# A change to a kernel

A Trainium2 kernel in raw Bass. Each change is traced through the code before it is run; then its result is given, and at the end why.

## The inputs

From the reference program:

~~~python
kernel_name = 'mk_prb_d2_jaxref_r8_92b0a2'
~~~

The reference program's inputs, by name, type and shape:

~~~text
L0_attn_x: float32 [1, 2048, 128]
L0_attn_norm_weight: float32 [128]
L0_attn_Wk: float32 [64, 128]
L0_attn_Wv: float32 [128, 128]
L0_attn_Wq: float32 [64, 128]
L0_attn_eta: float32 [64]
L0_attn_Wout: float32 [128, 128]
L0_ffn_w_gate: float32 [128, 16]
L0_ffn_w_noise: float32 [128, 16]
L0_ffn_W1: float32 [16, 128, 256]
L0_ffn_b1: float32 [16, 256]
L0_ffn_W2: float32 [16, 256, 128]
L0_ffn_b2: float32 [16, 128]
L1_attn_wq: float32 [1, 128, 128]
L1_attn_wk: float32 [1, 128, 128]
L1_attn_wv: float32 [1, 128, 128]
L1_attn_wo: float32 [128, 128]
L1_ffn_w1_w: float32 [512, 128]
L1_ffn_w1_s: float32 [512]
L1_ffn_w2_w: float32 [512, 128]
L1_ffn_w2_s: float32 [512]
L1_ffn_h1_w: float32 [512, 512]
L1_ffn_h1_s: float32 [512]
L1_ffn_h2_w: float32 [512, 512]
L1_ffn_h2_s: float32 [512]
L1_ffn_w3_w: float32 [128, 512]
L1_ffn_w3_s: float32 [128]
~~~

## The kernel

This version passes the check below. Parts that the changes do not touch are left out, as marked.

~~~python
from contextlib import ExitStack
import numpy as np
import concourse.bass as bass
from concourse import mybir
ALU = mybir.AluOpType
ACT = mybir.ActivationFunctionType
AX = mybir.AxisListType
F32 = mybir.dt.float32
I32 = mybir.dt.int32
P = 128
T, D = 2048, 128
NT = T // P
F = 64
HALF = 16
S = T // HALF
L = 2 * HALF
W = S - 1
SH = S // 2 + 1
N = float(F * D)
BANK = 512
EPS_LN, EPS_RMS, ETA_MIN = 1e-5, 1e-6, 1e-6
EXPERT = 1
EH = 256
HID = 512
TOLERANCE = 2.0 ** -8
HT4 = HID // P
ROT = 64
ZC = 256
C_ID, C_CAUSAL, C_ONES, C_END = 0, 128, 256, 384
RW = L + 2
R_N, R_0, R_CD, R_D, R_G, R_T, R_Q, R_B, R_R, R_E, R_X = range(L, L + 11)
R_Z = R_R + (R_R - R_D)
R_END = R_Z + 1
SCAN = R_X - R_N + 1
def shape_constants():
    c = np.zeros((P, C_END), np.float32)
    i = np.arange(P)
    c[:, C_ID:C_ID + P] = np.eye(P)
    c[:, C_CAUSAL:C_CAUSAL + P] = np.where(i[None, :] > i[:, None], -1e30, 0.0)
    c[:, C_ONES:C_ONES + P] = 1.0
    return c
class Order:
    def __init__(self, engine, semaphore):
        self.engine, self.semaphore, self.n, self.offset = engine, semaphore, 0, 0
    def did(self, instruction):
        instruction.then_inc(self.semaphore, 1)
        self.n += 1
        return self.n
    def need(self, n):
        self.engine.wait_ge(self.semaphore, n + self.offset)
def program(nc, a, out):
    with ExitStack() as ctx:
        def sb(name, shape, dt=F32):
            return ctx.enter_context(nc.sbuf_tensor(name, shape, dt))
        def sem(name):
            return ctx.enter_context(nc.semaphore(name))
        x = sb("x", [P, NT, D])
        xn = sb("xn", [P, NT, D])
        xT = sb("xT", [P, T])
# ... lines 60 to 67 left out
        etac = sb("etac", [P, 1])
# ... lines 69 to 78 left out
        at = [0]
        def take(n):
            at[0] += n
            return arena[:, at[0] - n:at[0]]
        wturn, wswap, wskip, wvT2, wo, WVO, s3 = (take(P) for _ in range(7))
        w1T, w2T, w3T = (take(HID) for _ in range(3))
        w3T = w3T.rearrange("p (m e) -> p m e", m=HT4)
        s1, s2, sh1, sh2, s1h, s12 = (take(HT4) for _ in range(6))
        a_tab = at[0]
        HT = take(2 * T).rearrange("p (h t) -> p h t", h=2)
        cosT, sinT = arena[:, a_tab:a_tab + T], arena[:, a_tab + T:a_tab + 2 * T]
        a_blocks = at[0]
        KU = take(SH * 2 * L).rearrange("p (c t i) -> p c t i", c=SH, t=2)
        UX = take(SH * (HALF + 1)).rearrange("p (c j) -> p c j", c=SH)
        VT = take(T + HALF)
        VX = take(S * (HALF + 1)).rearrange("p (s j) -> p s j", s=S)
        xrT = take(T)
        MOE = xrT
        KE = take(SH * HALF)
        QT, QE = (take(T // 2) for _ in range(2))
        XR = arena[:, at[0]:at[0] + T].rearrange("p (n d) -> p n d", n=NT)
        Gf = take((HALF + 1) * S)
        G = Gf.rearrange("p (j s) -> p j s", j=HALF + 1)
        CC = take(6 * (L + 1) * L)[0:W].rearrange("p (q j t) -> p q j t", q=6, j=L + 1)
        GG = take(L * L)[0:W].rearrange("p (j t) -> p j t", j=L)
        VC = take(L * L)[0:W].rearrange("p (j l) -> p j l", j=L)
        tmpA, tmpB = (Gf[0:W, L * L * i:L * L * (i + 1)].rearrange("p (j t) -> p j t", j=L) for i in range(2))
        tmpC, tmpD = (xrT[0:W, L * L * i:L * L * (i + 1)].rearrange("p (j t) -> p j t", j=L) for i in range(2))
        STf = take(R_END * RW)[0:W]
        ST = STf.rearrange("p (r t) -> p r t", t=RW)
        lane = take(12 * L)[0:W].rearrange("p (r t) -> p r t", t=L)
        VB, MM, KD, FD, M2, MR, MZ, DVS, VJJ, SB, T0, T1 = range(12)
        SG = take(L * SCAN)[0:W].rearrange("p (j k) -> p j k", k=SCAN)
        WS = take(L * SCAN)[0:W].rearrange("p (j k) -> p j k", k=SCAN)
        HG = take((L + 1) * 3)[0:W].rearrange("p (j k) -> p j k", k=3)
        S3 = take(L * 3)[0:W].rearrange("p (j k) -> p j k", k=3)
        SQ = take(L)[0:W]
# ... lines 116 to 119 left out
        wts, c0, c1 = take(L)[0:W], take(HALF)[0:W], take(L)[0:W]
        U32, UW, WM = (take(F)[0:L] for _ in range(3))
        VW, WSUM = (take(D)[0:L] for _ in range(2))
        MW = take(D)
# ... lines 124 to 130 left out
        KF = OJf[0:F, 0:T]
        MS, MQ, DIAG = OJf[0:F, 2 * T:2 * T + D], OJf[0:F, 2 * T + D:2 * T + 2 * D], OJf[:, 2 * T + 2 * D:2 * T + 3 * D]
        MT = OJf[:, 2 * T + 3 * D:2 * T + 3 * D + F]
# ... lines 134 to 137 left out
        def second(n):
            b_at[0] += n
            return arena[:, b_at[0] - n:b_at[0]]
# ... lines 141 to 145 left out
        PT = [second(T), xn[:, :, :].rearrange("p n d -> p (n d)")]
        assert b_at[0] <= at[0] <= 45000, (b_at, at)
        TH = [hB[:, 3, ZC * i:ZC * (i + 1)] for i in range(3)]
        ZG = hB[:, 3, 3 * ZC:4 * ZC]
        TURN = [hB[:, c, 0:2 * BANK].rearrange("p (k t) -> p k t", k=2) for c in range(2)]
        mxs, nbs, rsum, rinv = (lnt[:, i, :] for i in range(2, 6))
        PS = ctx.enter_context(nc.psum_tensor("PS", [P, 8, BANK], F32))
# ... lines 153 to 158 left out
        xr_ready, xn_ready, set_once = sem("xr_ready"), sem("xn_ready"), sem("set_once")
        xrt_done, xrt_act, xrt_dve = sem("xrt_done"), sem("xrt_act"), sem("xrt_dve")
        k_done, v_done, kphi_act, vt_ready, vx_ready = sem("k_done"), sem("v_done"), sem("kphi_act"), sem("vt_ready"), sem("vx_ready")
        eta_set, k_ready, ku_ready, ku_act = sem("eta_set"), sem("k_ready"), sem("ku_ready"), sem("ku_act")
        vgram_done, vgram_act, gram_done, gram_act, gram_dve, lanes_done, lanes_act = (
            sem(n) for n in ("vgram_done", "vgram_act", "gram_done", "gram_act", "gram_dve", "lanes_done", "lanes_act"))
        xnt_done, xnt_act, eh_done, eh_act, eo_done, eo_act = (sem(n) for n in ("xnt_done", "xnt_act", "eh_done", "eh_act", "eo_done", "eo_act"))
        q_done, qphi_act, q_ready, xres_ready = sem("q_done"), sem("qphi_act"), sem("q_ready"), sem("xres_ready")
# ... lines 167 to 191 left out
        def bank(b, rows=P, cols=BANK):
            return PS[0:rows, b, 0:cols]
        def groups_of(t):
            before = sum((u + 4) // 4 for u in range(t))
            return [(before + k, c, min(4, t + 1 - c)) for k, c in enumerate(range(0, t + 1, 4))]
        NU = HT4 * T // ZC
        counts = [3] * 8 + [2] * 4 + [0] * 5
        GATE_TILE = [list(range(sum(counts[:t]), sum(counts[:t + 1]))) for t in range(NT + 1)]
        GATE_BANK = [(6, 3, 2)[k] for n in counts for k in range(n)]
        GATE_AFTER = [max([w for w in range(u) if GATE_BANK[w] == GATE_BANK[u]], default=None) for u in range(NU)]
        assert len(GATE_BANK) == NU
        V_RUNS = [(b, s0, min(26, S - s0)) for b, s0 in zip((7, 2, 3, 5, 6), range(0, S, 26))]
        KU_RUNS = [(4, 0, 0, 15), (7, 1, 1, 15), (0, 0, 30, 9), (1, 1, 31, 9), (2, 0, 48, 8), (3, 1, 49, 8)]
        K2 = BANK // HALF
        BLOCKS = [(slice(0, HALF), slice(0, L)), (slice(HALF, L), slice(HALF, L))]
        LANE_RUNS = [(0, 5, 0), (5, 5, 0), (10, 5, 0), (15, 2, 0), (17, 5, 1), (22, 5, 1), (27, 5, 1), (32, 1, 1)]
        block = ctx.enter_context(nc.Block())
        x_dram = a["L0_attn_x"].rearrange("b (n p) d -> p (b n) d", p=P)
        out_dram = out.rearrange("b (n p) d -> p (b n) d", p=P)
        @block.sync
        def _(sp):
            for c in range(4):
                sp.dma_start(x[:, 4 * c:4 * c + 4, :], x_dram[:, 4 * c:4 * c + 4, :]).then_inc(x_in[c], 16)
            sp.dma_start(normw[:], a["L0_attn_norm_weight"].rearrange("(d o) -> d o", o=1)).then_inc(early_in, 16)
            sp.dma_start(etac[0:F, :], a["L0_attn_eta"].rearrange("(d o) -> d o", o=1)).then_inc(eta_in, 16)
            sp.dma_start(etac[F:P, :], a["L0_attn_eta"].rearrange("(d o) -> d o", o=1)).then_inc(eta_in, 16)
            sp.dma_start(w1e[:], a["L0_ffn_W1"][EXPERT]).then_inc(moe_in, 16)
            sp.dma_start(w2e[:], a["L0_ffn_W2"][EXPERT].rearrange("(k p) o -> p k o", p=P)).then_inc(moe_in, 16)
# ... lines 220 to 237 left out
        def general_path(engine, run):
            engine.wait_ge(flag_set, 1)
            agreed = engine.value_load(flag[0:1, 0:1], min_val=0, max_val=1)
            with engine.If(agreed == 0):
                run()
        @block.tensor
        def _(pe):
# ... lines 245 to 262 left out
            for ch in range(4):
                mm(bank(ch), wvT[:, :], xrT[:, ch * BANK:(ch + 1) * BANK], start=True, stop=True).then_inc(v_done, 1)
            pe.wait_ge(late_in, 32)
            pe.wait_ge(vt_ready, 2)
            for hf in range(2):
                for b in range(2):
                    ch = 2 * hf + b
                    i = mm(PS[64 * hf:64 * hf + F, b, :], wqT[:, :], xrT[:, ch * BANK:(ch + 1) * BANK], start=True, stop=True)
            i.then_inc(q_done, 1)
            pe.wait_ge(set_once, 6)
            def values_gram(r):
                b, s0, cnt = V_RUNS[r]
                pe.wait_ge(vt_ready, min((s0 + cnt) * HALF // BANK, 3) + 1)
                pe.wait_ge(vx_ready, (s0 + cnt - 1) * HALF // BANK + 1)
                if r >= 1:
                    pe.wait_ge(vt_ready, 4)
                if r >= 3:
                    pe.wait_ge(k_ready, 2)
                for s in range(s0, s0 + cnt):
                    i = mm(PS[0:L, b, (s - s0) * (HALF + 1):(s - s0 + 1) * (HALF + 1)], VT[:, HALF * s:HALF * s + L], VX[:, s, :], start=True, stop=True)
                i.then_inc(vgram_done, 1)
            def keys_gram(r):
                b, hf, c0, pairs = KU_RUNS[r]
                h0 = F * hf
                pe.wait_ge(ku_ready, 2 if r < 2 else 4)
                pe.wait_ge(ku_act, 2 if r < 2 else 4)
                if r == 1:
                    pe.wait_ge(vgram_act, 1)
                if r in (2, 3):
                    pe.wait_ge(qphi_act, 2)
                if r in (4, 5):
                    pe.wait_ge(vgram_act, r - 2)
                for p in range(pairs):
                    c = c0 + 2 * p
                    i = mm(PS[:, b, p * 2 * (HALF + 1):(p + 1) * 2 * (HALF + 1)], KU[h0:h0 + F, c:c + 2, :, :].rearrange("p c t i -> p (c t i)"),
                           UX[h0:h0 + F, c:c + 2, :].rearrange("p c j -> p (c j)"), start=True, stop=True)
                i.then_inc(gram_done, 1)
            values_gram(0)
            values_gram(1)
            values_gram(2)
            keys_gram(0)
            values_gram(3)
            values_gram(4)
            for r in range(1, 6):
                keys_gram(r)
            pe.wait_ge(vgram_act, 5)
            pe.wait_ge(gram_act, 6)
            pe.wait_ge(gram_dve, 6)
            for b, (r0, cnt, behind) in enumerate(LANE_RUNS):
                for r in range(r0, r0 + cnt):
                    j = (HALF if r == 0 else r - 1) if not behind else r - 1 - HALF
                    i = tr(PS[0:W, b, (r - r0) * 3 * L:(r - r0 + 1) * 3 * L], G[0:3 * L, j, behind:behind + W], ident[0:3 * L, 0:3 * L])
                i.then_inc(lanes_done, 1)
            pe.wait_ge(xn_ready, NT)
            for n in range(NT):
                if n % 4 == 0:
                    pe.wait_ge(lanes_act, n // 4 + 1)
# ... lines 320 to 324 left out
            mm(PS[0:L, 7, F:F + D], VT[:, T - L:T], woutT[:, :], start=True, stop=True)
            mm(PS[0:L, 7, F + D:F + 2 * D], ones[:, 0:L], woutT[:, :], start=True, stop=True).then_inc(last_done, 1)
            pe.wait_ge(moe_in, 64)
            pe.wait_ge(xnt_act, 4)
            pe.wait_ge(last_act, 3)
            for h in range(2):
                for ch in range(4):
                    mm(bank((4, 0)[h] + ch), w1e[:, h * P:(h + 1) * P], xT[:, ch * BANK:(ch + 1) * BANK], start=True, stop=True).then_inc(eh_done, 1)
            pe.wait_ge(eh_act, 8)
            for n in range(NT):
# ... lines 335 to 339 left out
            pe.wait_ge(eh_act, 4)
            mm(PS[0:L, 4, 0:1], lane[:, MM, :], con[0:W, C_ID + W - 1:C_ID + W], start=True, stop=True).then_inc(neg_done, 1)
            pe.wait_ge(small_in, 16 * 13)
            mm(PS[:, 7, 0:D], wvT2, wo, start=True, stop=True).then_inc(wvo_done, 1)
            pe.wait_ge(wts_ready, 1)
            mm(PS[0:L, 5, 0:1], wts, con[0:W, C_ID + W - 1:C_ID + W], start=True, stop=True).then_inc(wcol_done, 1)
            pe.wait_ge(c0_ready, 1)
            mm(PS[0:W - 1, 6, 0:HALF], con[0:W, C_ID + 1:C_ID + W], c0, start=True, stop=True).then_inc(shift_done, 1)
            pe.wait_ge(uw_ready, 2)
            pe.wait_ge(wvo_act, 1)
            mm(PS[0:F, 7, 0:D], UW, VW, start=True, stop=False)
            mm(PS[0:F, 7, 0:D], WM, WSUM, start=False, stop=True).then_inc(mw_done, 1)
            pe.wait_ge(agree_ready, 1)
            mm(PS[0:1, 4, 1:2], agree[0:W - 1, :], con[0:W - 1, C_ONES:C_ONES + 1], start=True, stop=True).then_inc(count_done, 1)
            def general():
                with pe.Fori(0, T) as t:
                    pe.wait_ge(state_ready, t + 1)
                    pe.wait_ge(token_ready, t + 1)
                    mm(PS[:, 0, 0:1], MS, kt, start=True, stop=True)
                    mm(PS[:, 1, 0:D], ones, DIAG, start=True, stop=True).then_inc(pred_done, 1)
                    pe.wait_ge(d2_ready, t + 1)
                    mm(PS[:, 2, 0:1], ones, d2, start=True, stop=True).then_inc(ss_done, 1)
                    pe.wait_ge(rows_ready, t + 1)
                    mm(PS[:, 3, 0:1], ones[0:F, :], rs, start=True, stop=True).then_inc(sum_done, 1)
                    pe.wait_ge(sq_rows_ready, t + 1)
                    mm(PS[:, 3, 1:2], ones[0:F, :], r2, start=True, stop=True).then_inc(sq_done, 1)
                pe.wait_ge(state_ready, T + 1)
                tr(PS[:, 0, 0:F], MS, con[0:F, C_ID:C_ID + F]).then_inc(gmt_done, 1)
                pe.wait_ge(gmt_act, 1)
                mm(PS[0:F, 7, 0:D], MT, woutT[:, :], start=True, stop=True).then_inc(gmw_done, 1)
                pe.wait_ge(gmw_act, 2)
            pe.wait_ge(mw_act, 2)
            general_path(pe, general)
            pe.wait_ge(q_ready, 1)
            pe.wait_ge(eo_act, 4)
            for n in range(NT):
# ... lines 376 to 379 left out
            def normed(c):
                b = 4 * (c % 2)
                pe.wait_ge(xn2_act, 2 * c + 2)
                pe.wait_ge(xn2_dve, 2 * c + 2)
                if c >= 2:
                    pe.wait_ge(xt2_act, c - 1)
                for n in range(4 * c, 4 * c + 4):
                    i = tr(PS[:, b, (n % 4) * P:(n % 4 + 1) * P], xn[:, n, :], ident)
                i.then_inc(xt2_done, 1)
            def projected(c):
                b = 4 * (c % 2)
                xc = xT[:, c * BANK:(c + 1) * BANK]
                pe.wait_ge(xt2_act, c + 1)
                if c >= 2:
                    pe.wait_ge(rope_dve, 2 * c - 2)
                    pe.wait_ge(skip_act, 2 * c - 2)
                mm(bank(b + 2), wturn, xc, start=True, stop=True).then_inc(turn_done, 1)
                mm(bank(b + 3), wswap, xc, start=True, stop=True).then_inc(turn_done, 1)
                mm(bank(b + 1), wskip, xc, start=True, stop=True).then_inc(skip_done, 1)
            def values(c):
                b = (0, 4, 1, 5)[c]
                pe.wait_ge(*((xt2_act, c + 3) if c < 2 else (skip_act, 2 * c + 2)))
                for n in range(4 * c, 4 * c + 4):
                    i = mm(PS[:, b, (n % 4) * P:(n % 4 + 1) * P], xT[:, n * P:(n + 1) * P], WVO, start=True, stop=True)
                i.then_inc(v1_done, 1)
# ... lines 405 to 414 left out
            def gated(u):
                m, c = u % HT4, u // HT4
                if GATE_AFTER[u] is not None:
                    pe.wait_ge(hA_ready, GATE_AFTER[u] + 1)
                for k, w in enumerate((w1T, w2T)):
                    i = mm(PS[:, GATE_BANK[u], k * ZC:(k + 1) * ZC], w[:, m * P:(m + 1) * P], xT[:, c * ZC:(c + 1) * ZC], start=True, stop=True)
                i.then_inc(z_done, 1)
            def scores(t):
# ... lines 423 to 428 left out
                for k, (gi, c, cnt) in enumerate(groups_of(t)):
                    if k == len(before) and k:
                        pe.wait_ge(hA_ready, max([u for u in range(NU) if GATE_BANK[u] == k], default=-1) + 1)
                    if k < len(before):
                        pe.wait_ge(p_ready, before[k][0] + 1)
# ... lines 434 to 437 left out
                    i.then_inc(s_done, 1)
            def turn_round(t, gi, c, cnt):
                pe.wait_ge(p_ready, gi + 1)
                if gi >= 2:
                    (pe.wait_ge(pt_act, gi // 2) if gi % 2 == 0 else pe.wait_ge(pt_dve, gi // 2))
                for b in range(c, c + cnt):
                    i = tr(PS[:, 4 + gi % 2, (b - c) * P:(b - c + 1) * P], Pr[t % 2][:, b * P:(b + 1) * P], ident)
                i.then_inc(pt_done, 1)
            def weighted(t, gi, c, cnt):
                if gi % 2 == 0:
                    pe.wait_ge(pt_act, gi // 2 + 1)
                else:
                    pe.wait_ge(pt_dve, gi // 2 + 1)
                if c == 0 and t:
                    pe.wait_ge(pv_read, t)
                for b in range(c, c + cnt):
                    i = mm(PS[:, 7, (t % 4) * D:(t % 4 + 1) * D], PT[t % 2][:, b * P:(b + 1) * P], V1[:, b, :], start=(b == 0), stop=(b == t))
                if c + cnt > t:
                    i.then_inc(pv_done, 1)
# ... lines 457 to 501 left out
        def _(act):
# ... lines 503 to 511 left out
            for b in range(2):
                act.wait_ge(xrt_done, b + 1)
                f(xrT[:, b * BANK:(b + 1) * BANK], bank(b), ACT.Copy, scale=normw[:, 0:1]).then_inc(xrt_act, 1)
            for h, (c0, c1) in enumerate(((0, BANK), (BANK, SH * HALF))):
                act.wait_ge(k_done, h + 1)
                n = o.did(f(KE[:, c0:c1], PS[:, 4:7, :].rearrange("p b c -> p (b c)")[:, c0:c1], ACT.Relu, scale=-1.0))
                o.need(n)
                f(KE[:, c0:c1], KE[:, c0:c1], ACT.Exp, scale=-1.0).then_inc(kphi_act, 1)
            zq = PS[:, 0:2, :].rearrange("p b c -> p (b c)")
            act.wait_ge(q_done, 1)
            f(QT, zq, ACT.Relu).then_inc(qphi_act, 1)
            n = o.did(f(QE, zq, ACT.Relu, scale=-1.0))
            o.need(n)
            for h, (c0, c1, d0) in enumerate(((0, K2, 0), (K2, SH, K2 - 1))):
                act.wait_ge(k_ready, h + 1)
                if h == 0:
                    act.wait_ge(eta_set, 1)
                f(KU[:, c0:c1, 1, 0:HALF], KU[:, c0:c1, 0, 0:HALF], ACT.Copy, scale=etac[:, 0:1]).then_inc(ku_act, 1)
                f(KU[:, d0:c1 - 1, 1, HALF:L], KU[:, d0 + 1:c1, 0, 0:HALF], ACT.Copy, scale=etac[:, 0:1]).then_inc(ku_act, 1)
            f(QE, QE, ACT.Exp, scale=-1.0).then_inc(qphi_act, 1)
            def values_gram(r):
                b, s0, cnt = V_RUNS[r]
                act.wait_ge(vgram_done, r + 1)
                f(G[2 * L:3 * L, :, s0:s0 + cnt].rearrange("p j s -> p s j"), PS[0:L, b, 0:cnt * (HALF + 1)].rearrange("p (s j) -> p s j", s=cnt),
                  ACT.Copy).then_inc(vgram_act, 1)
            def keys_gram(r):
                b, hf, c0, pairs = KU_RUNS[r]
                s0 = c0 + hf * (S - SH)
                act.wait_ge(gram_done, r + 1)
                f(G[0:2 * L, :, s0:s0 + 2 * pairs:2].rearrange("p j s -> p s j"),
                  PS[0:2 * L, b, 0:pairs * 2 * (HALF + 1)].rearrange("p (s e j) -> p s e j", s=pairs, e=2)[:, :, 0, :], ACT.Copy).then_inc(gram_act, 1)
            act.wait_ge(xrt_done, 4)
            values_gram(0)
            values_gram(1)
            values_gram(2)
            keys_gram(0)
            values_gram(3)
            values_gram(4)
            for r in range(1, 6):
                keys_gram(r)
            for b, (r0, cnt, behind) in enumerate(LANE_RUNS):
                act.wait_ge(lanes_done, b + 1)
                src = PS[0:W, b, 0:cnt * 3 * L].rearrange("p (j q t) -> p q j t", q=3, t=L)
                if behind:
                    i = f(CC[:, 0:3, r0:r0 + cnt, HALF:L], src[:, :, :, 0:HALF], ACT.Copy)
                else:
                    i = f(CC[:, 0:3, r0:r0 + cnt, :], src, ACT.Copy)
                i.then_inc(lanes_act, 1)
            for ch in range(4):
                act.wait_ge(xnt_done, ch + 1)
                f(xT[:, ch * BANK:(ch + 1) * BANK], bank(ch), ACT.Copy).then_inc(xnt_act, 1)
            act.wait_ge(last_done, 1)
            f(U32, PS[0:L, 7, 0:F], ACT.Copy).then_inc(last_act, 1)
            f(VW, PS[0:L, 7, F:F + D], ACT.Copy).then_inc(last_act, 1)
            f(WSUM, PS[0:L, 7, F + D:F + 2 * D], ACT.Copy).then_inc(last_act, 1)
            act.wait_ge(moe_in, 64)
            for h in range(2):
                for ch in range(4):
                    act.wait_ge(eh_done, 4 * h + ch + 1)
                    f(HT[:, h, ch * BANK:(ch + 1) * BANK], bank((4, 0)[h] + ch), ACT.Relu, bias=b1e[:, h:h + 1]).then_inc(eh_act, 1)
            act.wait_ge(neg_done, 1)
            f(negm, PS[0:L, 4, 0:1], ACT.Copy, scale=-1.0).then_inc(neg_act, 1)
            act.wait_ge(b_ready, 1)
            f(lane[:, SB, :], lane[:, T0, :], ACT.Sqrt).then_inc(sb_ready, 1)
            act.wait_ge(set_once, 6)
            for j in range(L):
                if 20 <= j < 24:
                    ch = j - 20
                    act.wait_ge(eo_done, ch + 1)
                    f(MOE[:, ch * BANK:(ch + 1) * BANK], bank(ch), ACT.Copy).then_inc(eo_act, 1)
                act.wait_ge(ssq_ready, j + 1)
                f(SG[:, j, 2:11].rearrange("p (g k) -> p g k", k=3)[:, :, 0:2], SQ[:, j:j + 1].unsqueeze(2).broadcast_to([W, 3, 2]),
                  ACT.Sqrt).then_inc(sigma_ready, 1)
                act.wait_ge(w_ready, j + 1)
                f(HG[:, j + 1, 1:3], WS[:, j, SCAN - 1:SCAN].broadcast_to([W, 2]), ACT.Sqrt).then_inc(h_ready, 1)
            act.wait_ge(wvo_done, 1)
            f(WVO, PS[:, 7, 0:D], ACT.Copy).then_inc(wvo_act, 1)
            act.wait_ge(mw_done, 1)
            for h0 in (0, F):
                f(MW[h0:h0 + F, :], PS[0:F, 7, 0:D], ACT.Copy).then_inc(mw_act, 1)
            def general():
                with act.Fori(0, T) as t:
                    act.wait_ge(ss_done, t + 1)
                    f(sp_, PS[:, 2, 0:1], ACT.Sqrt).then_inc(s_ready, 1)
                    act.wait_ge(var_s_ready, t + 1)
                    f(sd, var, ACT.Sqrt).then_inc(sd_s_ready, 1)
                act.wait_ge(gmt_done, 1)
                f(MT, PS[:, 0, 0:F], ACT.Copy).then_inc(gmt_act, 1)
                act.wait_ge(gmw_done, 1)
                for h0 in (0, F):
                    f(MW[h0:h0 + F, :], PS[0:F, 7, 0:D], ACT.Copy).then_inc(gmw_act, 1)
            general_path(act, general)
            act.wait_ge(var2_ready, 1)
            f(lnt[:, 1, :], lnt[:, 0, :], ACT.Sqrt).then_inc(sd2_ready, 1)
            def normed(c):
                for n in range(4 * c, 4 * c + 2):
                    f(xn[:, n, :], x[:, n, :], ACT.Identity, scale=lnt[:, 1, n:n + 1], bias=lnt[:, 6, n:n + 1]).then_inc(xn2_act, 1)
            act.wait_ge(shift_ready, 1)
            def transposed(c):
                act.wait_ge(xt2_done, c + 1)
                f(xT[:, c * BANK:(c + 1) * BANK], bank(4 * (c % 2)), ACT.Copy).then_inc(xt2_act, 1)
            normed(0)
            normed(1)
            transposed(0)
            for c in range(4):
# ... lines 617 to 622 left out
                act.wait_ge(skip_done, c + 1)
                f(qT1[0:ROT, cols], PS[0:ROT, b + 1, :], ACT.Copy).then_inc(skip_act, 1)
                f(kT1[0:ROT, cols], PS[ROT:P, b + 1, :], ACT.Copy).then_inc(skip_act, 1)
            for c in range(4):
                act.wait_ge(v1_done, c + 1)
                f(V1[:, 4 * c:4 * c + 4, :].rearrange("p n d -> p (n d)"), bank((0, 4, 1, 5)[c]), ACT.Copy).then_inc(v1_act, 1)
            def tanh(u):
                act.wait_ge(z_done, u + 1)
                if u == 0:
                    act.wait_ge(scales_ready, 2)
                if u >= 3:
                    act.wait_ge(hA_ready, u - 2)
                f(TH[u % 3], PS[:, GATE_BANK[u], 0:ZC], ACT.Tanh, scale=s1h[:, u % HT4:u % HT4 + 1]).then_inc(tanh_ready, 1)
            def turned_back(t):
                for gi, c, cnt in groups_of(t):
                    if gi % 2 == 0:
                        act.wait_ge(pt_done, gi + 1)
                        f(PT[t % 2][:, c * P:(c + cnt) * P], PS[:, 4, 0:cnt * P], ACT.Copy).then_inc(pt_act, 1)
                        yield
            for t in range(NT + 1):
# ... lines 643 to 660 left out
                        u = 4 * ch + m
                        act.wait_ge(done, u + 1)
                        f(dst[:, m, ch * BANK:(ch + 1) * BANK], bank(u % 8), ACT.Gelu, scale=s_[:, m:m + 1]).then_inc(read, 1)
        @block.gpsimd
        def _(pool):
            tt = nc.gpsimd.tensor_tensor
            o = Order(pool, pool_order)
            nc.gpsimd.memset(VX[:, :, HALF:HALF + 1], 1.0).then_inc(set_once, 1)
            nc.gpsimd.memset(VT[:, T:T + HALF], 0.0).then_inc(set_once, 1)
            nc.gpsimd.memset(UX[:, :, HALF:HALF + 1], 1.0).then_inc(set_once, 1)
            nc.gpsimd.memset(KU[:, SH - 1, :, HALF:L], 0.0).then_inc(set_once, 1)
            nc.gpsimd.memset(SG, 0.0).then_inc(set_once, 1)
            nc.gpsimd.memset(HG, 0.0).then_inc(set_once, 1)
            nc.gpsimd.memset(CC[:, 3, :, L - 1:L], 0.0).then_inc(set_once, 1)
            nc.gpsimd.memset(GG[:, HALF - 1:L, 0:HALF], 0.0).then_inc(set_once, 1)
            nc.gpsimd.memset(STf, 0.0).then_inc(set_once, 1)
            nc.gpsimd.memset(EC[:, 0:1], 1.0 + EPS_LN).then_inc(set_once, 1)
            nc.gpsimd.memset(EC[:, 1:2], -EPS_LN).then_inc(set_once, 1)
            pool.wait_ge(set_once, 11)
            nc.gpsimd.memset(SG[:, :, SCAN - 1:SCAN], 1.0).then_inc(set_once, 1)
            nc.gpsimd.memset(ST[:, R_E, 0:1], EPS_LN).then_inc(set_once, 1)
            nc.gpsimd.memset(ST[:, R_X, 1:2], -EPS_LN).then_inc(set_once, 1)
            for ch in range(4):
                pool.wait_ge(vt_ready, ch + 1)
                nc.gpsimd.tensor_copy(VX[:, 32 * ch:32 * ch + 32, 0:HALF], VT[:, ch * BANK:(ch + 1) * BANK].rearrange("p (s i) -> p s i", i=HALF)).then_inc(vx_ready, 1)
            pool.wait_ge(qphi_act, 2)
            tt(QT, QT, QE, ALU.add).then_inc(q_ready, 1)
            pool.wait_ge(rows_set, 3)
            for dst, a_, b_ in ((tmpC, M2, KD), (tmpD, MR, FD)):
                for js, ts in BLOCKS:
                    x_, y_ = lane[:, a_, js], lane[:, b_, ts]
                    sh = [W, js.stop - js.start, ts.stop - ts.start]
                    tt(dst[:, js, ts], x_.unsqueeze(2).broadcast_to(sh), y_.unsqueeze(1).broadcast_to(sh), ALU.mult).then_inc(outer_ready, 1)
            pool.wait_ge(vc_ready, 2)
            for j in range(L - 2):
                n = L - 2 - j
                tt(OJ[j], CC[:, 0, j + 1, j + 2:L].unsqueeze(1).broadcast_to([W, n, n]), VC[:, j, j + 1:L - 1].unsqueeze(2).broadcast_to([W, n, n]),
                   ALU.mult).then_inc(oj_ready, 1)
            xf, xnf = x[:, :, :].rearrange("p n d -> p (n d)"), xn[:, :, :].rearrange("p n d -> p (n d)")
            pool.wait_ge(xn_ready, NT)
            n = o.did(tt(xf, xf, xnf, ALU.add))
            pool.wait_ge(eo_act, 4)
            o.need(n)
            n = o.did(tt(xf, xf, MOE, ALU.add))
            o.need(n)
            tt(x[:, :, :], x[:, :, :], b2e[:, :].unsqueeze(1).broadcast_to([P, NT, D]), ALU.add).then_inc(xres_ready, 1)
            for c in range(4):
                cols = slice(c * BANK, (c + 1) * BANK)
                pool.wait_ge(rope_dve, 2 * c + 2)
                tt(kT1[ROT:P, cols], TURN[c % 2][ROT:P, 0, :], TURN[c % 2][ROT:P, 1, :], ALU.add).then_inc(turned_pool, 1)
        @block.vector
        def _(dve):
# ... lines 713 to 715 left out
            R = [lane[:, i, :] for i in range(12)]
            def last():
                need(o.n)
            def statistics(h):
                for n in range(8 * h, 8 * h + 8):
                    if n % 4 == 0:
                        dve.wait_ge(x_in[n // 4], 16)
                    did(v.bn_stats(st[:, n, :], x[:, n, :]))
                last()
                for n in range(8 * h, 8 * h + 8):
                    did(v.bn_aggr(mv[:, n, :], st[:, n, :]))
                last()
                did(v.tensor_scalar(lnt[:, 0, 8 * h:8 * h + 8], mv[:, 8 * h:8 * h + 8, 1], EPS_LN, None, ALU.add))
                v.tensor_scalar(lnt[:, 1, 8 * h:8 * h + 8], mv[:, 8 * h:8 * h + 8, 1], 1.0 + EPS_RMS, EPS_RMS * EPS_LN, ALU.mult, ALU.add).then_inc(var_ready, 1)
            def rms_normed(h):
                dve.wait_ge(sd_ready, h + 1)
                did(v.reciprocal(lnt[:, 0:2, 8 * h:8 * h + 8], lnt[:, 0:2, 8 * h:8 * h + 8]))
                last()
                for n in range(8 * h, 8 * h + 8):
                    v.tensor_scalar(XR[:, n, :], x[:, n, :], mv[:, n, 0:1], lnt[:, 1, n:n + 1], ALU.subtract, ALU.mult).then_inc(xr_ready, 1)
            statistics(0)
            statistics(1)
            rms_normed(0)
            rms_normed(1)
            dve.wait_ge(early_in, 16 * 4)
            for b in range(2, 4):
                dve.wait_ge(xrt_done, b + 1)
                v.tensor_scalar(xrT[:, b * BANK:(b + 1) * BANK], bank(b), normw[:, 0:1], None, ALU.mult).then_inc(xrt_dve, 1)
            dve.wait_ge(eta_in, 32)
            did(v.scalar_tensor_tensor(out=etac[:, :], in0=etac[:, :], scalar=-1.0, in1=etac[:, :], op0=ALU.mult, op1=ALU.max))
            last()
            v.tensor_scalar(etac[:, :], etac[:, :], ETA_MIN, None, ALU.max).then_inc(eta_set, 1)
            dve.wait_ge(eta_set, 1)
            dve.wait_ge(set_once, 6)
            def values(ch):
                dve.wait_ge(v_done, ch + 1)
                v.tensor_copy(VT[:, ch * BANK:(ch + 1) * BANK], bank(ch)).then_inc(vt_ready, 1)
            def keys(h):
                c0, c1, d0 = ((0, K2, 0), (K2, SH, K2 - 1))[h]
                z = PS[:, 4:7, :].rearrange("p b c -> p (b c)")[:, c0 * HALF:c1 * HALF].rearrange("p (c i) -> p c i", i=HALF)
                dve.wait_ge(kphi_act, h + 1)
                v.scalar_tensor_tensor(out=KU[:, c0:c1, 0, 0:HALF], in0=z, scalar=0.0, in1=KE[:, c0 * HALF:c1 * HALF].rearrange("p (c i) -> p c i", i=HALF),
                                       op0=ALU.max, op1=ALU.add).then_inc(k_ready, 1)
                dve.wait_ge(k_ready, h + 1)
                v.tensor_copy(KU[:, d0:c1 - 1, 0, HALF:L], KU[:, d0 + 1:c1, 0, 0:HALF]).then_inc(ku_ready, 1)
                v.tensor_scalar(UX[:, c0:c1, 0:HALF], KU[:, c0:c1, 0, 0:HALF], etac[:, 0:1], None, ALU.mult).then_inc(ku_ready, 1)
            values(0)
            values(1)
            keys(0)
            values(2)
            values(3)
            keys(1)
            for n in range(NT):
                v.tensor_scalar(xn[:, n, :], x[:, n, :], mv[:, n, 0:1], lnt[:, 0, n:n + 1], ALU.subtract, ALU.mult).then_inc(xn_ready, 1)
            dve.wait_ge(xrt_done, 4)
            for r, (b, hf, c0_, pairs) in enumerate(KU_RUNS):
                s0 = c0_ + hf * (S - SH) + 1
                dve.wait_ge(gram_done, r + 1)
                v.tensor_copy(G[0:2 * L, :, s0:s0 + 2 * pairs - 1:2].rearrange("p j s -> p s j"),
                              PS[2 * L:4 * L, b, 0:pairs * 2 * (HALF + 1)].rearrange("p (s e j) -> p s e j", s=pairs, e=2)[:, :, 1, :]).then_inc(gram_dve, 1)
            aT, bT, V = (CC[:, q, 1:L + 1, :] for q in range(3))
            KAP, FUS, Dv = (CC[:, q, 0, :] for q in range(3))
            def diagonal(m, first=0, right=0):
                return m.rearrange("p j t -> p (j t)")[:, first * (L + 1) + right:L * L - right * L:L + 1]
            def rows_of(r, js, ts):
                return R[r][:, js].unsqueeze(2).broadcast_to([W, js.stop - js.start, ts.stop - ts.start])
            def columns_of(r, js, ts):
                return r[:, ts].unsqueeze(1).broadcast_to([W, js.stop - js.start, ts.stop - ts.start])
            dve.wait_ge(set_once, 14)
            dve.wait_ge(lanes_act, 8)
            did(v.tensor_scalar(R[VB], Dv, 2.0 / D, None, ALU.mult))
            did(v.tensor_tensor(R[KD], KAP, Dv, ALU.mult))
            did(v.tensor_tensor(R[FD], FUS, Dv, ALU.mult))
            did(v.tensor_copy(R[DVS], Dv))
            did(v.tensor_copy(ST[:, R_N, 0:L - 1], diagonal(V, 1)))
            last()
            v.tensor_scalar(R[M2], R[FD], 2.0 / N, None, ALU.mult).then_inc(rows_set, 1)
            v.tensor_scalar(R[MR], R[FD], -2.0 / N / N, None, ALU.mult).then_inc(rows_set, 1)
            v.tensor_scalar(R[MM], R[FD], 1.0 / N, None, ALU.mult).then_inc(mrow_ready, 1)
            did(v.tensor_scalar(R[MZ], R[FD], float(np.sqrt(2.0 * D)) / N, None, ALU.mult))
            for js, ts in BLOCKS:
                did(v.tensor_tensor(tmpA[:, js, ts], rows_of(DVS, js, ts), columns_of(R[VB], js, ts), ALU.mult))
            last()
            for js, ts in BLOCKS:
                v.scalar_tensor_tensor(out=VC[:, js, ts], in0=V[:, js, ts], scalar=2.0, in1=tmpA[:, js, ts], op0=ALU.mult, op1=ALU.subtract).then_inc(vc_ready, 1)
            v.tensor_scalar(R[DVS], R[DVS], float(np.sqrt(2.0 / D)), None, ALU.mult).then_inc(rows_set, 1)
            did(v.tensor_tensor(R[T0], diagonal(bT), diagonal(V), ALU.mult))
            did(v.tensor_tensor(R[T1], R[FD], R[FD], ALU.mult))
# ... lines 804 to 809 left out
            last()
            v.tensor_scalar(R[T0], R[T0], 1.0 / N, 0.0, ALU.mult, ALU.max).then_inc(b_ready, 1)
            dve.wait_ge(rows_set, 3)
            for js, ts in BLOCKS:
# ... lines 814 to 846 left out
            for j in range(L):
# ... lines 848 to 874 left out
                need(s3_)
                v.tensor_scalar(SQ[:, j + 1:j + 2], S3[:, j, 2:3], 0.0, None, ALU.max).then_inc(ssq_ready, 1)
                if n > 0:
                    need(t1)
# ... lines 879 to 884 left out
            last()
            v.tensor_scalar(wts, SG[:, :, 2], rh[:, 1:2], None, ALU.mult).then_inc(wts_ready, 1)
            dve.wait_ge(sb_ready, 1)
            v.scalar_tensor_tensor(out=c0, in0=SG[:, 0:HALF, 2], scalar=rh[:, 0:1], in1=R[SB][:, 0:HALF], op0=ALU.mult, op1=ALU.mult).then_inc(c0_ready, 1)
            dve.wait_ge(wts_ready, 1)
            cc = did(v.tensor_tensor(c1, wts, R[SB], ALU.mult))
# ... lines 891 to 894 left out
            last()
            v.tensor_scalar(UW, U32, wcol, None, ALU.mult).then_inc(uw_ready, 1)
            v.tensor_scalar(WM, con[0:L, C_ONES:C_ONES + F], wcol, negm, ALU.mult, ALU.mult).then_inc(uw_ready, 1)
            need(cc)
# ... lines 899 to 902 left out
            last()
            v.tensor_scalar(agree, bound, TOLERANCE, None, ALU.is_le).then_inc(agree_ready, 1)
            dve.wait_ge(count_done, 1)
            v.tensor_scalar(flag[:, :], PS[0:1, 4, 1:2], W - 1.5, None, ALU.is_ge).then_inc(flag_set, 1)
            def general():
                lo = Order(dve, loop_order)
# ... lines 909 to 914 left out
                with dve.Fori(0, T) as t:
# ... lines 916 to 919 left out
                    lo.need(n)
                    v.tensor_scalar(DIAG, ident, vt, None, ALU.mult).then_inc(token_ready, 1)
                    dve.wait_ge(pred_done, t + 1)
                    n = lo.did(v.tensor_tensor(dv_, vt, PS[:, 0, 0:1], ALU.subtract))
# ... lines 924 to 941 left out
                    lo.need(n)
                    v.tensor_scalar(MS, MS, rinv_, None, ALU.mult).then_inc(state_ready, 1)
                    assert lo.n == n0 + per
                dve.wait_ge(state_ready, T + 1)
# ... lines 946 to 962 left out
            need(i)
            v.tensor_scalar(lnt[:, 0, :], mv[:, :, 1], EPS_LN, None, ALU.add).then_inc(var2_ready, 1)
            dve.wait_ge(small_in, 16 * 13)
            v.tensor_scalar(s1h, s1, 0.5, None, ALU.mult).then_inc(scales_ready, 1)
            v.scalar_tensor_tensor(out=s12, in0=s1, scalar=0.5, in1=s2, op0=ALU.mult, op1=ALU.mult).then_inc(scales_ready, 1)
            dve.wait_ge(sd2_ready, 1)
            need(did(v.reciprocal(lnt[:, 1, :], lnt[:, 1, :])))
            v.scalar_tensor_tensor(out=lnt[:, 6, :], in0=mv[:, :, 0], scalar=-1.0, in1=lnt[:, 1, :], op0=ALU.mult, op1=ALU.mult).then_inc(shift_ready, 1)
            def normed(c):
                for n in range(4 * c + 2, 4 * c + 4):
                    v.tensor_scalar(xn[:, n, :], x[:, n, :], mv[:, n, 0:1], lnt[:, 1, n:n + 1], ALU.subtract, ALU.mult).then_inc(xn2_dve, 1)
# ... lines 974 to 990 left out
            def gate(u):
                m, c = u % HT4, u // HT4
                dve.wait_ge(tanh_ready, u + 1)
                if u:
                    dve.wait_ge(hA_ready, u)
                need(did(v.scalar_tensor_tensor(out=ZG, in0=TH[u % 3], scalar=1.0, in1=PS[:, GATE_BANK[u], 0:ZC], op0=ALU.add, op1=ALU.mult)))
                v.scalar_tensor_tensor(out=hA[:, m, c * ZC:(c + 1) * ZC], in0=PS[:, GATE_BANK[u], ZC:2 * ZC], scalar=s12[:, m:m + 1], in1=ZG,
                                       op0=ALU.mult, op1=ALU.mult).then_inc(hA_ready, 1)
            def turned_back(t):
                for gi, c, cnt in groups_of(t):
                    if gi % 2 == 1:
                        dve.wait_ge(pt_done, gi + 1)
                        v.tensor_copy(PT[t % 2][:, c * P:(c + cnt) * P], PS[:, 5, 0:cnt * P]).then_inc(pt_dve, 1)
                        yield
            for t in range(NT + 1):
                if t < NT:
# ... lines 1007 to 1013 left out
                    if g1 > g0:
                        need(did(v.tensor_reduce(mxs[:, t:t + 1], top, AX.X, ALU.max)))
                        top = mxs[:, t:t + 1]
                    v.tensor_scalar(nbs[:, t:t + 1], top, -1.0 / D, None, ALU.mult).then_inc(bias_ready, 1)
                copies = turned_back(t - 1) if t else iter(())
                for _ in copies:
# ... lines 1020 to 1043 left out
INPUTS = ["L0_attn_x", "L0_attn_norm_weight", "L0_attn_eta", "L0_ffn_W1", "L0_ffn_W2", "L0_ffn_b2", "L1_attn_wo", "L1_ffn_w3_s"]
TRANSPOSED = {"WkT": "L0_attn_Wk", "WvT": "L0_attn_Wv", "WqT": "L0_attn_Wq", "WoutT": "L0_attn_Wout", "w1_T": "L1_ffn_w1_w", "w2_T": "L1_ffn_w2_w"}
BY_PARTITION = {"s1": "L1_ffn_w1_s", "s2": "L1_ffn_w2_s", "sh1": "L1_ffn_h1_s", "sh2": "L1_ffn_h2_s"}
def rotary_tables():
    freqs = np.power(np.float32(10000.0), -np.arange(ROT // 2, dtype=np.float32) / np.float32(ROT // 2))
    angle = (np.arange(T, dtype=np.float32)[None, :] * freqs[:, None]).astype(np.float32)
    cos, sin = np.cos(angle).astype(np.float32), np.sin(angle).astype(np.float32)
    return np.concatenate([cos] * 4), np.concatenate([-sin, sin] * 2)
def kernel(**inputs):
# ... lines 1053 to 1069 left out
    aps = {n: nc.dram_tensor(n, v.shape, mybir.dt.from_np(v.dtype), kind="ExternalInput").ap() for n, v in arrays.items()}
    out = nc.dram_tensor("out", (1, T, D), F32, kind="ExternalOutput").ap()
# ... lines 1072 to 1074 left out
~~~

## The check

Each version is built for the chip and then run in the instruction-level simulator with its race detector on. The run must end, and the outputs must be finite and agree with the reference within bounds. A version can fail by a data race, a semaphore race, a deadlock, NaN or inf, wrong values, a read of memory that it has not written, or a refusal by the build. The simulator fills memory that was never written with NaN and refuses most reads of bytes that still belong to an earlier tile.

## Change 1, to the kernel above

~~~diff
--- before.py
+++ after.py
@@ -89,13 +89,14 @@
         cosT, sinT = arena[:, a_tab:a_tab + T], arena[:, a_tab + T:a_tab + 2 * T]
         a_blocks = at[0]
         KU = take(SH * 2 * L).rearrange("p (c t i) -> p c t i", c=SH, t=2)
-        UX = take(SH * (HALF + 1)).rearrange("p (c j) -> p c j", c=SH)
+        UXf = take(SH * 2 * (HALF + 1))
+        UX = UXf.rearrange("p (c h j) -> p c h j", c=SH, h=2)
         VT = take(T + HALF)
         VX = take(S * (HALF + 1)).rearrange("p (s j) -> p s j", s=S)
         xrT = take(T)
         MOE = xrT
         KE = take(SH * HALF)
-        QT, QE = (take(T // 2) for _ in range(2))
+        QT, QE = take(T // 2), xT[:, 0:T // 2]
         XR = arena[:, at[0]:at[0] + T].rearrange("p (n d) -> p n d", n=NT)
         Gf = take((HALF + 1) * S)
         G = Gf.rearrange("p (j s) -> p j s", j=HALF + 1)
@@ -201,7 +202,7 @@
         GATE_AFTER = [max([w for w in range(u) if GATE_BANK[w] == GATE_BANK[u]], default=None) for u in range(NU)]
         assert len(GATE_BANK) == NU
         V_RUNS = [(b, s0, min(26, S - s0)) for b, s0 in zip((7, 2, 3, 5, 6), range(0, S, 26))]
-        KU_RUNS = [(4, 0, 0, 15), (7, 1, 1, 15), (0, 0, 30, 9), (1, 1, 31, 9), (2, 0, 48, 8), (3, 1, 49, 8)]
+        KU_RUNS = [(b, c0, min(15, SH - c0)) for b, c0 in zip((4, 7, 0, 1, 2), range(0, SH, 15))]
         K2 = BANK // HALF
         BLOCKS = [(slice(0, HALF), slice(0, L)), (slice(HALF, L), slice(HALF, L))]
         LANE_RUNS = [(0, 5, 0), (5, 5, 0), (10, 5, 0), (15, 2, 0), (17, 5, 1), (22, 5, 1), (27, 5, 1), (32, 1, 1)]
@@ -269,7 +270,7 @@
                     ch = 2 * hf + b
                     i = mm(PS[64 * hf:64 * hf + F, b, :], wqT[:, :], xrT[:, ch * BANK:(ch + 1) * BANK], start=True, stop=True)
             i.then_inc(q_done, 1)
-            pe.wait_ge(set_once, 6)
+            pe.wait_ge(set_once, 17)
             def values_gram(r):
                 b, s0, cnt = V_RUNS[r]
                 pe.wait_ge(vt_ready, min((s0 + cnt) * HALF // BANK, 3) + 1)
@@ -282,20 +283,18 @@
                     i = mm(PS[0:L, b, (s - s0) * (HALF + 1):(s - s0 + 1) * (HALF + 1)], VT[:, HALF * s:HALF * s + L], VX[:, s, :], start=True, stop=True)
                 i.then_inc(vgram_done, 1)
             def keys_gram(r):
-                b, hf, c0, pairs = KU_RUNS[r]
-                h0 = F * hf
-                pe.wait_ge(ku_ready, 2 if r < 2 else 4)
+                b, c0, cnt = KU_RUNS[r]
+                pe.wait_ge(ku_ready, 3 if r < 2 else 6)
                 pe.wait_ge(ku_act, 2 if r < 2 else 4)
                 if r == 1:
                     pe.wait_ge(vgram_act, 1)
                 if r in (2, 3):
                     pe.wait_ge(qphi_act, 2)
-                if r in (4, 5):
-                    pe.wait_ge(vgram_act, r - 2)
-                for p in range(pairs):
-                    c = c0 + 2 * p
-                    i = mm(PS[:, b, p * 2 * (HALF + 1):(p + 1) * 2 * (HALF + 1)], KU[h0:h0 + F, c:c + 2, :, :].rearrange("p c t i -> p (c t i)"),
-                           UX[h0:h0 + F, c:c + 2, :].rearrange("p c j -> p (c j)"), start=True, stop=True)
+                if r == 4:
+                    pe.wait_ge(vgram_act, 2)
+                for c in range(c0, c0 + cnt):
+                    i = mm(PS[0:2 * L, b, (c - c0) * 2 * (HALF + 1):(c - c0 + 1) * 2 * (HALF + 1)], KU[:, c, :, :].rearrange("p t i -> p (t i)"),
+                           UX[:, c, :, :].rearrange("p h j -> p (h j)"), start=True, stop=True)
                 i.then_inc(gram_done, 1)
             values_gram(0)
             values_gram(1)
@@ -303,11 +302,11 @@
             keys_gram(0)
             values_gram(3)
             values_gram(4)
-            for r in range(1, 6):
+            for r in range(1, 5):
                 keys_gram(r)
             pe.wait_ge(vgram_act, 5)
-            pe.wait_ge(gram_act, 6)
-            pe.wait_ge(gram_dve, 6)
+            pe.wait_ge(gram_act, 3)
+            pe.wait_ge(gram_dve, 2)
             for b, (r0, cnt, behind) in enumerate(LANE_RUNS):
                 for r in range(r0, r0 + cnt):
                     j = (HALF if r == 0 else r - 1) if not behind else r - 1 - HALF
@@ -535,11 +534,13 @@
                 f(G[2 * L:3 * L, :, s0:s0 + cnt].rearrange("p j s -> p s j"), PS[0:L, b, 0:cnt * (HALF + 1)].rearrange("p (s j) -> p s j", s=cnt),
                   ACT.Copy).then_inc(vgram_act, 1)
             def keys_gram(r):
-                b, hf, c0, pairs = KU_RUNS[r]
-                s0 = c0 + hf * (S - SH)
+                b, c0, cnt = KU_RUNS[r]
                 act.wait_ge(gram_done, r + 1)
-                f(G[0:2 * L, :, s0:s0 + 2 * pairs:2].rearrange("p j s -> p s j"),
-                  PS[0:2 * L, b, 0:pairs * 2 * (HALF + 1)].rearrange("p (s e j) -> p s e j", s=pairs, e=2)[:, :, 0, :], ACT.Copy).then_inc(gram_act, 1)
+                for h in range(2):
+                    first, end = max(c0, h), min(c0 + cnt, SH - 1 + h)
+                    i = f(G[0:2 * L, :, first + h * (S - SH):end + h * (S - SH)].rearrange("p j s -> p s j"),
+                          PS[0:2 * L, b, 0:cnt * 2 * (HALF + 1)].rearrange("p (c h j) -> p c h j", c=cnt, h=2)[:, first - c0:end - c0, h, :], ACT.Copy)
+                i.then_inc(gram_act, 1)
             act.wait_ge(xrt_done, 4)
             values_gram(0)
             values_gram(1)
@@ -547,8 +548,8 @@
             keys_gram(0)
             values_gram(3)
             values_gram(4)
-            for r in range(1, 6):
-                keys_gram(r)
+            keys_gram(2)
+            keys_gram(4)
             for b, (r0, cnt, behind) in enumerate(LANE_RUNS):
                 act.wait_ge(lanes_done, b + 1)
                 src = PS[0:W, b, 0:cnt * 3 * L].rearrange("p (j q t) -> p q j t", q=3, t=L)
@@ -557,6 +558,7 @@
                 else:
                     i = f(CC[:, 0:3, r0:r0 + cnt, :], src, ACT.Copy)
                 i.then_inc(lanes_act, 1)
+            act.wait_ge(q_ready, 1)
             for ch in range(4):
                 act.wait_ge(xnt_done, ch + 1)
                 f(xT[:, ch * BANK:(ch + 1) * BANK], bank(ch), ACT.Copy).then_inc(xnt_act, 1)
@@ -573,7 +575,7 @@
             f(negm, PS[0:L, 4, 0:1], ACT.Copy, scale=-1.0).then_inc(neg_act, 1)
             act.wait_ge(b_ready, 1)
             f(lane[:, SB, :], lane[:, T0, :], ACT.Sqrt).then_inc(sb_ready, 1)
-            act.wait_ge(set_once, 6)
+            act.wait_ge(set_once, 17)
             for j in range(L):
                 if 20 <= j < 24:
                     ch = j - 20
@@ -667,7 +669,6 @@
             o = Order(pool, pool_order)
             nc.gpsimd.memset(VX[:, :, HALF:HALF + 1], 1.0).then_inc(set_once, 1)
             nc.gpsimd.memset(VT[:, T:T + HALF], 0.0).then_inc(set_once, 1)
-            nc.gpsimd.memset(UX[:, :, HALF:HALF + 1], 1.0).then_inc(set_once, 1)
             nc.gpsimd.memset(KU[:, SH - 1, :, HALF:L], 0.0).then_inc(set_once, 1)
             nc.gpsimd.memset(SG, 0.0).then_inc(set_once, 1)
             nc.gpsimd.memset(HG, 0.0).then_inc(set_once, 1)
@@ -676,7 +677,7 @@
             nc.gpsimd.memset(STf, 0.0).then_inc(set_once, 1)
             nc.gpsimd.memset(EC[:, 0:1], 1.0 + EPS_LN).then_inc(set_once, 1)
             nc.gpsimd.memset(EC[:, 1:2], -EPS_LN).then_inc(set_once, 1)
-            pool.wait_ge(set_once, 11)
+            pool.wait_ge(set_once, 14)
             nc.gpsimd.memset(SG[:, :, SCAN - 1:SCAN], 1.0).then_inc(set_once, 1)
             nc.gpsimd.memset(ST[:, R_E, 0:1], EPS_LN).then_inc(set_once, 1)
             nc.gpsimd.memset(ST[:, R_X, 1:2], -EPS_LN).then_inc(set_once, 1)
@@ -733,6 +734,10 @@
                 last()
                 for n in range(8 * h, 8 * h + 8):
                     v.tensor_scalar(XR[:, n, :], x[:, n, :], mv[:, n, 0:1], lnt[:, 1, n:n + 1], ALU.subtract, ALU.mult).then_inc(xr_ready, 1)
+            v.memset(UX[0:F, :, 1, :], 0.0).then_inc(set_once, 1)
+            v.memset(UX[F:P, :, 0, :], 0.0).then_inc(set_once, 1)
+            v.memset(UX[0:F, :, 0, HALF:HALF + 1], 1.0).then_inc(set_once, 1)
+            v.memset(UX[F:P, :, 1, HALF:HALF + 1], 1.0).then_inc(set_once, 1)
             statistics(0)
             statistics(1)
             rms_normed(0)
@@ -746,7 +751,7 @@
             last()
             v.tensor_scalar(etac[:, :], etac[:, :], ETA_MIN, None, ALU.max).then_inc(eta_set, 1)
             dve.wait_ge(eta_set, 1)
-            dve.wait_ge(set_once, 6)
+            dve.wait_ge(set_once, 17)
             def values(ch):
                 dve.wait_ge(v_done, ch + 1)
                 v.tensor_copy(VT[:, ch * BANK:(ch + 1) * BANK], bank(ch)).then_inc(vt_ready, 1)
@@ -758,7 +763,9 @@
                                        op0=ALU.max, op1=ALU.add).then_inc(k_ready, 1)
                 dve.wait_ge(k_ready, h + 1)
                 v.tensor_copy(KU[:, d0:c1 - 1, 0, HALF:L], KU[:, d0 + 1:c1, 0, 0:HALF]).then_inc(ku_ready, 1)
-                v.tensor_scalar(UX[:, c0:c1, 0:HALF], KU[:, c0:c1, 0, 0:HALF], etac[:, 0:1], None, ALU.mult).then_inc(ku_ready, 1)
+                for hf in range(2):
+                    h0 = slice(F * hf, F * hf + F)
+                    v.tensor_scalar(UX[h0, c0:c1, hf, 0:HALF], KU[h0, c0:c1, 0, 0:HALF], etac[h0, 0:1], None, ALU.mult).then_inc(ku_ready, 1)
             values(0)
             values(1)
             keys(0)
@@ -768,11 +775,14 @@
             for n in range(NT):
                 v.tensor_scalar(xn[:, n, :], x[:, n, :], mv[:, n, 0:1], lnt[:, 0, n:n + 1], ALU.subtract, ALU.mult).then_inc(xn_ready, 1)
             dve.wait_ge(xrt_done, 4)
-            for r, (b, hf, c0_, pairs) in enumerate(KU_RUNS):
-                s0 = c0_ + hf * (S - SH) + 1
+            for r in (1, 3):
+                b, c0_, cnt = KU_RUNS[r]
                 dve.wait_ge(gram_done, r + 1)
-                v.tensor_copy(G[0:2 * L, :, s0:s0 + 2 * pairs - 1:2].rearrange("p j s -> p s j"),
-                              PS[2 * L:4 * L, b, 0:pairs * 2 * (HALF + 1)].rearrange("p (s e j) -> p s e j", s=pairs, e=2)[:, :, 1, :]).then_inc(gram_dve, 1)
+                for h in range(2):
+                    s0 = c0_ + h * (S - SH)
+                    i = v.tensor_copy(G[0:2 * L, :, s0:s0 + cnt].rearrange("p j s -> p s j"),
+                                      PS[0:2 * L, b, 0:cnt * 2 * (HALF + 1)].rearrange("p (c h j) -> p c h j", c=cnt, h=2)[:, :, h, :])
+                i.then_inc(gram_dve, 1)
             aT, bT, V = (CC[:, q, 1:L + 1, :] for q in range(3))
             KAP, FUS, Dv = (CC[:, q, 0, :] for q in range(3))
             def diagonal(m, first=0, right=0):
@@ -781,7 +791,7 @@
                 return R[r][:, js].unsqueeze(2).broadcast_to([W, js.stop - js.start, ts.stop - ts.start])
             def columns_of(r, js, ts):
                 return r[:, ts].unsqueeze(1).broadcast_to([W, js.stop - js.start, ts.stop - ts.start])
-            dve.wait_ge(set_once, 14)
+            dve.wait_ge(set_once, 17)
             dve.wait_ge(lanes_act, 8)
             did(v.tensor_scalar(R[VB], Dv, 2.0 / D, None, ALU.mult))
             did(v.tensor_tensor(R[KD], KAP, Dv, ALU.mult))
~~~

### Trace

1. The diff, in order.
   - UX becomes `[P, 65, 2, 17]`, QE moves from the arena to `xT[:, 0:1024]`.
   - KU_RUNS becomes five runs on banks 4, 7, 0, 1, 2.
   - PE: `set_once` 17, ku_ready 3/6, new keys_gram matmuls, one wait dropped, gram_act 3 and gram_dve 2.
   - ACT: keys_gram copies both halves for runs 0, 2, 4; new `q_ready` wait; `set_once` 17.
   - Pool: the UX memset goes; wait 11 becomes 14.
   - DVE: four UX memsets, waits at 17, two UX products per half, gram copies for runs 1, 3.

2. Space. UX grows from 65·17 = 1105 to 2210 words and QE gives back 1024, so `at` rises by 81. The limit is `assert b_at[0] <= at[0] <= 45000`. Printed takes up to MW add to about 35369 words after the change; if OJ holds squares of 30 down to 1 it adds 9455, giving 44824. Lines 116 to 119 and 124 to 130 are left out, so the total cannot be formed. Slack of 176 words for small columns looks plausible, and moving QE shows space was counted. A residual risk of refusal stays.

3. Arena aliasing. XR starts where the next take begins, now after QT, and 2048 words still lie inside Gf's 2176. G writers wait `xrt_done` 4 on both ACT and DVE. Layer-1 buffers from `second` start at `a_blocks`, which is before UX and unmoved. Layer-0 buffers slide up under them, but the printed layer-1 writes follow the second norm, which needs the finished x. The bodies at 141 to 145 are not shown.

4. QE in xT: can xT be overwritten while QE is live? ACT writes Relu then Exp into QE, with `o.need(n)` between. Pool waits `qphi_act` 2 and reads in `tt(QT, QT, QE, ALU.add).then_inc(q_ready, 1)`. ACT now has `act.wait_ge(q_ready, 1)` before the xT copies. The WAR is ordered. Could it deadlock? Pool before that point needs set_once 14, vt_ready 4 and qphi_act 2; ACT issued both qphi_act increments much earlier. No cycle. PE reads xT only after `xnt_act` 4.

5. set_once counts. Pool memsets before its wait: VX, VT, KU, SG, HG, CC, GG, STf, EC, EC = 10. DVE adds 4, so 14; then 3 more make 17. Two engines now increment one semaphore: can a wait be met by different mixtures? Pool's 14 is reachable only with all ten and all four, since the last three follow that wait. Every other printed wait is 17, the full total. The DVE memsets precede DVE's own wait at 17, so Pool cannot starve. Each wait has a single meeting set.

6. UX contents. Rows 0:64 get zeros at h=1 and one at (h=0, j=16); rows 64:128 the mirror. The products write `UX[h0, c0:c1, hf, 0:HALF]`, rows 0:64 h=0 and rows 64:128 h=1. These regions are disjoint, and all 34 columns on all 128 rows are written. PE waits set_once 17 and ku_ready before reading. Operands start at partitions 0 or 64, with `etac[h0]` in the same quadrant as its tensor input; legal on VectorE.

7. keys_gram on PE. keys(0) gives ku_ready 3, keys(1) makes 6; ku_act 2 and 4. Run 0 reads c 0..14, run 1 c 15..29. keys(0) fills KU 0..31 and shifted halves 0..30, enough. Run 2 starts at 30 and waits 6 and 4. Run 4 is c 60..64; `KU[:, 64, :, HALF:L]` is zeroed by Pool. lhsT is [128, 64], rhs [128, 34], output 15·34 = 510 ≤ 512 columns. The zero blocks kill the other half's rows, so h=0 columns hold the lower Gram and h=1 the upper. Each matmul starts and stops alone on disjoint columns, so cleared written-bits lose nothing.

8. Banks. Bank 4 held key scores: `ku_ready` 3 follows DVE's keys(0) read and that followed the ACT read. Bank 7 (run 1) waits vgram_act 1. Banks 0, 1 held q; qphi_act 2 comes after both Relu reads. Bank 2 (run 4) was values run 1; vgram_act 2 closes it. The dropped wait for bank 3 is no longer needed, since lanes wait vgram_act 5. Concurrent readers: ACT takes banks 4, 0, 2 and DVE takes 7, 1; no sharing.

9. Evacuation coverage, S−SH = 63. ACT run 0: h=0 s 0:15, h=1 first=1 gives s 64:78. DVE run 1: 15:30 and 78:93. ACT run 2: 30:45 and 93:108. DVE run 3: 45:60 and 108:123. ACT run 4: h=0 ends at 64 so 60:64; h=1 60:65 gives 123:128. All 0..127 once, shapes such as [64, 14, 17] on both sides. The c=64 lower copy, whose shifted half is zero rather than the next chunk, is skipped, as is upper c=0.

10. Only the second of the two copies increments gram_act or gram_dve. Is the first copy covered? The Trainium skill's PSUM page says ScalarE and VectorE queues are strict FIFO and that an engine-attached update fires on completion. The later copy's increment therefore stands for the earlier one under in-order completion, which the counting in `Order.need` also relies on. How the detector treats this is a small remaining risk.

11. Counts at the join: ACT runs three keys_gram, giving 3; DVE two, giving 2. PE waits `gram_act` 3 and `gram_dve` 2 before LANE_RUNS. gram_done waits are 1, 3, 5 on ACT and 2, 4 on DVE, reached by PE in order. Values runs 3 and 4 on PE need vt_ready 4 and k_ready 2, independent of gram readers. No cycle.

12. Weighing. No printed line shows a fault. The riskiest new access is QE inside xT, closed by `act.wait_ge(q_ready, 1)`. The leftover risks are the unprinted arena total against 45000 and the uncounted first copies. The forecast is a pass.

Verdict before the run: it passes the check (chance of passing: 83 in 100).

### Result

The version passed the check.

## Why change 1 passed

A near version failed with a data race:

~~~text
RaceCondition: Serialization hazard (Pool instruction with Q7 core 4 writing SBUF partitions 64-79 then Pool instruction with Q7 core 0 writing SBUF partitions 64-79): the earlier instruction is Pool instruction #6 and engine Pool is only synchronized with Pool instructions through #4 when the current instruction issues; two Q7 cores both reading, or both writing, the same 16 SBUF partitions at the same time can corrupt data and hang the Pool engine (seen on trn2 hardware). Make the Pool engine wait for the earlier instruction's completion before it issues the current one.
Earlier instruction:
[cut]
~~~

From that version to this one:

~~~diff
--- before.py
+++ after.py
@@ -271,5 +271,5 @@
                     i = mm(PS[64 * hf:64 * hf + F, b, :], wqT[:, :], xrT[:, ch * BANK:(ch + 1) * BANK], start=True, stop=True)
             i.then_inc(q_done, 1)
-            pe.wait_ge(set_once, 9)
+            pe.wait_ge(set_once, 17)
             def values_gram(r):
                 b, s0, cnt = V_RUNS[r]
@@ -576,5 +576,5 @@
             act.wait_ge(b_ready, 1)
             f(lane[:, SB, :], lane[:, T0, :], ACT.Sqrt).then_inc(sb_ready, 1)
-            act.wait_ge(set_once, 9)
+            act.wait_ge(set_once, 17)
             for j in range(L):
                 if 20 <= j < 24:
@@ -670,8 +670,4 @@
             nc.gpsimd.memset(VX[:, :, HALF:HALF + 1], 1.0).then_inc(set_once, 1)
             nc.gpsimd.memset(VT[:, T:T + HALF], 0.0).then_inc(set_once, 1)
-            nc.gpsimd.memset(UX[0:F, :, 1, :], 0.0).then_inc(set_once, 1)
-            nc.gpsimd.memset(UX[F:P, :, 0, :], 0.0).then_inc(set_once, 1)
-            nc.gpsimd.memset(UX[0:F, :, 0, HALF:HALF + 1], 1.0).then_inc(set_once, 1)
-            nc.gpsimd.memset(UX[F:P, :, 1, HALF:HALF + 1], 1.0).then_inc(set_once, 1)
             nc.gpsimd.memset(KU[:, SH - 1, :, HALF:L], 0.0).then_inc(set_once, 1)
             nc.gpsimd.memset(SG, 0.0).then_inc(set_once, 1)
@@ -739,4 +735,8 @@
                 for n in range(8 * h, 8 * h + 8):
                     v.tensor_scalar(XR[:, n, :], x[:, n, :], mv[:, n, 0:1], lnt[:, 1, n:n + 1], ALU.subtract, ALU.mult).then_inc(xr_ready, 1)
+            v.memset(UX[0:F, :, 1, :], 0.0).then_inc(set_once, 1)
+            v.memset(UX[F:P, :, 0, :], 0.0).then_inc(set_once, 1)
+            v.memset(UX[0:F, :, 0, HALF:HALF + 1], 1.0).then_inc(set_once, 1)
+            v.memset(UX[F:P, :, 1, HALF:HALF + 1], 1.0).then_inc(set_once, 1)
             statistics(0)
             statistics(1)
@@ -752,5 +752,5 @@
             v.tensor_scalar(etac[:, :], etac[:, :], ETA_MIN, None, ALU.max).then_inc(eta_set, 1)
             dve.wait_ge(eta_set, 1)
-            dve.wait_ge(set_once, 9)
+            dve.wait_ge(set_once, 17)
             def values(ch):
                 dve.wait_ge(v_done, ch + 1)
~~~

The place most exposed was the setup of UX. Its block-diagonal form needs zeros and ones on partition ranges `0:F` and `F:P`, where the passing kernel had one 128-partition memset. The version puts these four writes on VectorE: `v.memset(UX[F:P, :, 0, :], 0.0)` and its three neighbours, each with `then_inc(set_once, 1)`. Pool keeps only its ten other memsets before `pool.wait_ge(set_once, 14)`, and every printed consumer waits for 17, the full total 10 + 4 + 3.

The near version issued the same four memsets from `nc.gpsimd`, with no wait between them and their neighbours. The message reports cores 4 and 0 both writing partitions 64-79. Pool cores count from the operand's start, so a write starting at partition 64 gives core 0 partitions 64-79, while a full-height write gives them to core 4. Two cores may then write one 16-partition group at once. The message names Pool instruction #6, writer core 4, and a later one by core 0; the likely pair is a full-height memset before `UX[F:P, :, 0, :]`, though the instruction numbering is not printed. The GPSIMD page adds that consecutive Pool instructions are no barrier between cores. Moving the four to VectorE removes these start-64 Pool writes; the later printed `kT1[ROT:P, cols]` adds on Pool are unchanged by the change.

On a chip. No chip run of this version is shown, and a pass in the simulator leaves that open.

The trace in hindsight. Step 5 decided the counts and step 6 the contents of UX, but step 6 tested the memsets for values, coverage, PE's waits and start partition and never asked why they sit on VectorE rather than Pool; the Pool core rule went unmentioned. Step 12 names QE in xT as the riskiest access; the near run's failure went away when the UX memsets left Pool. The result settles two doubts: the arena total in step 2, which rested on left-out takes and a guessed OJ size, and the uncounted first copies in step 10, as far as the simulator goes. Step 3 also rested on unshown bodies.

To carry over. When a Pool memset is split into partition ranges that start elsewhere than 0, check whether neighbouring Pool instructions without a wait give the same 16 partitions to a different core, and whether the writes were moved to another engine.
